# Set-up phase of the kernel: parameter loads merged into broadcast DMAs, the log-parameter loads given their own semaphore, and the sine step moved ahead of the token weights

A Trainium2 kernel in raw Bass, reviewed for correctness before it was run.

## The reference

~~~python
import numpy as np
import jax
import jax.numpy as jnp
def _softmax(x, axis=-1):
    return jax.nn.softmax(x, axis=axis)
def _gelu(x):
    return jax.nn.gelu(x, approximate=True)
def _silu(x):
    return jax.nn.silu(x)
def _sigmoid(x):
    return jax.nn.sigmoid(x)
def _layernorm(x, axis=-1, eps=1e-05):
    m = jnp.mean(x, axis=axis, keepdims=True)
    v = jnp.var(x, axis=axis, keepdims=True)
    return (x - m) / jnp.sqrt(v + eps)
def _scatter_add(tgt, idx, src, axis=0):
    return tgt.at[idx].add(src)
def _segment_sum(src, seg, n):
    return jax.ops.segment_sum(src, seg, n)
kernel_name = 'mk_vit_tower_d1_tok_img256_r4_666a66'
def setup_inputs(seed: int=0):
    np.random.seed(seed)
    _w = jnp.asarray
    def _rec_inputs():
        import jax
        import jax.numpy as jnp
        _rk = jax.random.key(seed)
        x = -0.000202321 + 1.00025 * jax.random.normal(jax.random.fold_in(_rk, 1), (8, 64, 56, 56), jnp.float32)
        return x
    x = _rec_inputs()
    def _L0_tok_setup():
        import jax, jax.numpy as jnp
        import numpy as np
        B, C, H, W = (8, 64, 56, 56)
        K = 3
        def _unfold3x3(x):
            b, c, h, w = x.shape
            xp = jnp.pad(x, ((0, 0), (0, 0), (1, 1), (1, 1)))
            patches = jnp.stack([xp[:, :, i:i + h, j:j + w] for i in range(K) for j in range(K)], axis=2)
            return patches.reshape(b, c * K * K, h * w).transpose(0, 2, 1)
        key = jax.random.key(seed)
        ks = jax.random.split(key, 8)
        d = C * K * K
        s1 = 1.0 / np.sqrt(d)
        s2 = 1.0 / np.sqrt(C)
        return {'x': jax.random.normal(ks[0], (B, C, H, W), jnp.float32), 'W1': jax.random.uniform(ks[1], (d, C), jnp.float32, -s1, s1), 'b1': jax.random.uniform(ks[2], (C,), jnp.float32, -s1, s1), 'W2': jax.random.uniform(ks[3], (C, d), jnp.float32, -s2, s2), 'b2': jax.random.uniform(ks[4], (d,), jnp.float32, -s2, s2), 'W3': jax.random.uniform(ks[5], (d, C), jnp.float32, -s1, s1), 'b3': jax.random.uniform(ks[6], (C,), jnp.float32, -s1, s1)}
    _L0_tok_all = _L0_tok_setup()
    _L0_tok_in = {k: v for k, v in _L0_tok_all.items() if k in ('W1', 'b1', 'W2', 'b2', 'W3', 'b3')}
    del _L0_tok_all
    def _L0_attn_setup():
        import jax, jax.numpy as jnp
        import numpy as np
        import math
        B_SZ, L_SEQ, IN_DIM, D_MODEL, OUT_DIM = (8, 1024, 64, 128, 64)
        RMIN, RMAX = (0.8, 0.99)
        def _reference_tuple_inner(inputs, nu_log, theta_log, gamma_log, B_re, B_im, C_re, C_im, D):
            skip = jnp.einsum('blh,dh->bld', inputs, D)
            L = inputs.shape[1]
            A = jnp.exp(jax.lax.complex(-jnp.exp(nu_log), jnp.exp(theta_log)))
            Bc = jax.lax.complex(B_re, B_im) * jnp.exp(gamma_log)[:, None]
            u = jnp.einsum('blh,dh->bld', inputs.astype(jnp.complex64), Bc)
            H = A[:, None] ** jnp.arange(L)
            n = 2 * L
            h_f = jnp.fft.fft(H, n=n, axis=1)
            u_f = jnp.fft.fft(u, n=n, axis=1)
            x = jnp.fft.ifft(u_f * h_f.T, axis=1)[:, :L]
            y = jnp.einsum('blh,nh->bln', x, jax.lax.complex(C_re, C_im)).real + skip
            return (x, y)
        key = jax.random.key(seed)
        ks = jax.random.split(key, 9)
        inputs = jax.random.normal(ks[0], (B_SZ, L_SEQ, IN_DIM), dtype=jnp.float32)
        u1 = jax.random.uniform(ks[1], (D_MODEL,), dtype=jnp.float32)
        u2 = jax.random.uniform(ks[2], (D_MODEL,), dtype=jnp.float32)
        nu_log = jnp.log(-0.5 * jnp.log(u1 * (RMAX + RMIN) * (RMAX - RMIN) + RMIN ** 2))
        theta_log = jnp.log(2 * math.pi * u2)
        gamma_log = jnp.sqrt(1.0 - jnp.exp(-jnp.exp(nu_log)) ** 2)
        B_re = jax.random.uniform(ks[3], (D_MODEL, IN_DIM), dtype=jnp.float32) / math.sqrt(2 * IN_DIM)
        B_im = jax.random.uniform(ks[4], (D_MODEL, IN_DIM), dtype=jnp.float32) / math.sqrt(2 * IN_DIM)
        C_re = jax.random.uniform(ks[5], (OUT_DIM, D_MODEL), dtype=jnp.float32) / math.sqrt(D_MODEL)
        C_im = jax.random.uniform(ks[6], (OUT_DIM, D_MODEL), dtype=jnp.float32) / math.sqrt(D_MODEL)
        D = jax.random.uniform(ks[7], (OUT_DIM, IN_DIM), dtype=jnp.float32) / math.sqrt(IN_DIM)
        return {'inputs': inputs, 'nu_log': nu_log, 'theta_log': theta_log, 'gamma_log': gamma_log, 'B_re': B_re, 'B_im': B_im, 'C_re': C_re, 'C_im': C_im, 'D': D}
    _L0_attn_all = _L0_attn_setup()
    _L0_attn_in = {k: v for k, v in _L0_attn_all.items() if k in ('nu_log', 'theta_log', 'gamma_log', 'B_re', 'B_im', 'C_re', 'C_im', 'D')}
    del _L0_attn_all
    def _L0_ffn_setup():
        import jax, jax.numpy as jnp
        import numpy as np
        BN_EPS = 0.001
        def _bn(h, g, b, m, v):
            return g * (h - m) * jax.lax.rsqrt(v + BN_EPS) + b
        key = jax.random.key(seed)
        ks = jax.random.split(key, 8)
        B, F, Df = (64, 64, 64)
        E, H, D = (8, 64, 64)
        s1 = 1.0 / np.sqrt(Df)
        s2 = 1.0 / np.sqrt(H)
        return {'x': jax.random.normal(ks[0], (B, F, Df), jnp.float32), 'Wr': jax.random.normal(ks[1], (Df, E), jnp.float32) * s1, 'br': jnp.zeros((E,), jnp.float32), 'W1': jax.random.normal(ks[2], (E, Df, H), jnp.float32) * s1, 'b1': jnp.zeros((E, H), jnp.float32), 'g1': jnp.ones((E, H), jnp.float32), 'be1': jnp.zeros((E, H), jnp.float32), 'm1': jnp.zeros((E, H), jnp.float32), 'v1': jnp.ones((E, H), jnp.float32), 'W2': jax.random.normal(ks[3], (E, H, H), jnp.float32) * s2, 'b2': jnp.zeros((E, H), jnp.float32), 'g2': jnp.ones((E, H), jnp.float32), 'be2': jnp.zeros((E, H), jnp.float32), 'm2': jnp.zeros((E, H), jnp.float32), 'v2': jnp.ones((E, H), jnp.float32), 'Wo': jax.random.normal(ks[4], (E, H, D), jnp.float32) * s2, 'bo': jnp.zeros((E, D), jnp.float32)}
    _L0_ffn_all = _L0_ffn_setup()
    _L0_ffn_in = {k: v for k, v in _L0_ffn_all.items() if k in ('Wr', 'br', 'W1', 'b1', 'g1', 'be1', 'm1', 'v1', 'W2', 'b2', 'g2', 'be2', 'm2', 'v2', 'Wo', 'bo')}
    del _L0_ffn_all
    return {'x': x, 'L0_tok_W1': _L0_tok_in['W1'], 'L0_tok_b1': _L0_tok_in['b1'], 'L0_tok_W2': _L0_tok_in['W2'], 'L0_tok_b2': _L0_tok_in['b2'], 'L0_tok_W3': _L0_tok_in['W3'], 'L0_tok_b3': _L0_tok_in['b3'], 'L0_attn_nu_log': _L0_attn_in['nu_log'], 'L0_attn_theta_log': _L0_attn_in['theta_log'], 'L0_attn_gamma_log': _L0_attn_in['gamma_log'], 'L0_attn_B_re': _L0_attn_in['B_re'], 'L0_attn_B_im': _L0_attn_in['B_im'], 'L0_attn_C_re': _L0_attn_in['C_re'], 'L0_attn_C_im': _L0_attn_in['C_im'], 'L0_attn_D': _L0_attn_in['D'], 'L0_ffn_Wr': _L0_ffn_in['Wr'], 'L0_ffn_br': _L0_ffn_in['br'], 'L0_ffn_W1': _L0_ffn_in['W1'], 'L0_ffn_b1': _L0_ffn_in['b1'], 'L0_ffn_g1': _L0_ffn_in['g1'], 'L0_ffn_be1': _L0_ffn_in['be1'], 'L0_ffn_m1': _L0_ffn_in['m1'], 'L0_ffn_v1': _L0_ffn_in['v1'], 'L0_ffn_W2': _L0_ffn_in['W2'], 'L0_ffn_b2': _L0_ffn_in['b2'], 'L0_ffn_g2': _L0_ffn_in['g2'], 'L0_ffn_be2': _L0_ffn_in['be2'], 'L0_ffn_m2': _L0_ffn_in['m2'], 'L0_ffn_v2': _L0_ffn_in['v2'], 'L0_ffn_Wo': _L0_ffn_in['Wo'], 'L0_ffn_bo': _L0_ffn_in['bo']}
def reference(x, L0_tok_W1, L0_tok_b1, L0_tok_W2, L0_tok_b2, L0_tok_W3, L0_tok_b3, L0_attn_nu_log, L0_attn_theta_log, L0_attn_gamma_log, L0_attn_B_re, L0_attn_B_im, L0_attn_C_re, L0_attn_C_im, L0_attn_D, L0_ffn_Wr, L0_ffn_br, L0_ffn_W1, L0_ffn_b1, L0_ffn_g1, L0_ffn_be1, L0_ffn_m1, L0_ffn_v1, L0_ffn_W2, L0_ffn_b2, L0_ffn_g2, L0_ffn_be2, L0_ffn_m2, L0_ffn_v2, L0_ffn_Wo, L0_ffn_bo):
    import jax
    import jax.numpy as jnp
    def _L0_tok_ref(x, W1, b1, W2, b2, W3, b3):
        import jax, jax.numpy as jnp
        import numpy as np
        B, C, H, W = (8, 64, 56, 56)
        K = 3
        def _unfold3x3(x):
            b, c, h, w = x.shape
            xp = jnp.pad(x, ((0, 0), (0, 0), (1, 1), (1, 1)))
            patches = jnp.stack([xp[:, :, i:i + h, j:j + w] for i in range(K) for j in range(K)], axis=2)
            return patches.reshape(b, c * K * K, h * w).transpose(0, 2, 1)
        t = _unfold3x3(x)
        h1 = jax.nn.relu(jnp.einsum('bld,dc->blc', t, W1) + b1)
        s = jax.nn.sigmoid(jnp.einsum('blc,cd->bld', h1, W2) + b2)
        out = jnp.einsum('bld,dc->blc', t * s, W3) + b3
        return out
    def _L0_attn_ref(inputs, nu_log, theta_log, gamma_log, B_re, B_im, C_re, C_im, D):
        import jax, jax.numpy as jnp
        import numpy as np
        import math
        B_SZ, L_SEQ, IN_DIM, D_MODEL, OUT_DIM = (8, 1024, 64, 128, 64)
        RMIN, RMAX = (0.8, 0.99)
        def _reference_tuple_inner(inputs, nu_log, theta_log, gamma_log, B_re, B_im, C_re, C_im, D):
            skip = jnp.einsum('blh,dh->bld', inputs, D)
            L = inputs.shape[1]
            A = jnp.exp(jax.lax.complex(-jnp.exp(nu_log), jnp.exp(theta_log)))
            Bc = jax.lax.complex(B_re, B_im) * jnp.exp(gamma_log)[:, None]
            u = jnp.einsum('blh,dh->bld', inputs.astype(jnp.complex64), Bc)
            H = A[:, None] ** jnp.arange(L)
            n = 2 * L
            h_f = jnp.fft.fft(H, n=n, axis=1)
            u_f = jnp.fft.fft(u, n=n, axis=1)
            x = jnp.fft.ifft(u_f * h_f.T, axis=1)[:, :L]
            y = jnp.einsum('blh,nh->bln', x, jax.lax.complex(C_re, C_im)).real + skip
            return (x, y)
        return _reference_tuple_inner(inputs, nu_log, theta_log, gamma_log, B_re, B_im, C_re, C_im, D)[1]
    def _L0_ffn_ref(x, Wr, br, W1, b1, g1, be1, m1, v1, W2, b2, g2, be2, m2, v2, Wo, bo):
        import jax, jax.numpy as jnp
        import numpy as np
        BN_EPS = 0.001
        def _bn(h, g, b, m, v):
            return g * (h - m) * jax.lax.rsqrt(v + BN_EPS) + b
        feat = jnp.mean(x, axis=0)
        w = jax.nn.softmax(feat @ Wr + br, axis=-1)
        h = jnp.einsum('bfd,edh->bfeh', x, W1) + b1
        h = jax.nn.relu(_bn(h, g1, be1, m1, v1))
        h = jnp.einsum('bfeh,ehk->bfek', h, W2) + b2
        h = jax.nn.relu(_bn(h, g2, be2, m2, v2))
        y = jnp.einsum('bfeh,ehd->bfed', h, Wo) + bo
        return jnp.einsum('bfed,fe->bfd', y, w)
    h = _L0_tok_ref(x, L0_tok_W1, L0_tok_b1, L0_tok_W2, L0_tok_b2, L0_tok_W3, L0_tok_b3)
    h = h + _L0_attn_ref(_layernorm(h, axis=-1), L0_attn_nu_log, L0_attn_theta_log, L0_attn_gamma_log, L0_attn_B_re, L0_attn_B_im, L0_attn_C_re, L0_attn_C_im, L0_attn_D)
    h = h + _L0_ffn_ref(_layernorm(h, axis=-1), L0_ffn_Wr, L0_ffn_br, L0_ffn_W1, L0_ffn_b1, L0_ffn_g1, L0_ffn_be1, L0_ffn_m1, L0_ffn_v1, L0_ffn_W2, L0_ffn_b2, L0_ffn_g2, L0_ffn_be2, L0_ffn_m2, L0_ffn_v2, L0_ffn_Wo, L0_ffn_bo)
    return h
_drawn_inputs = setup_inputs
def setup_inputs(seed=0):
    import zlib
    import numpy as np
    out = dict(_drawn_inputs(seed))
    spreads = {'L0_ffn_br': (0.0, 0.1),
     'L0_ffn_b1': (0.0, 0.328),
     'L0_ffn_g1': (1.0, 0.2),
     'L0_ffn_be1': (0.0, 0.312),
     'L0_ffn_m1': (0.0, 0.332),
     'L0_ffn_v1': (1.0, 0.555),
     'L0_ffn_b2': (0.0, 0.1),
     'L0_ffn_g2': (1.0, 0.2),
     'L0_ffn_be2': (0.0, 0.1),
     'L0_ffn_m2': (0.0, 0.1),
     'L0_ffn_v2': (1.0, 0.6),
     'L0_ffn_bo': (0.0, 0.1)}
    factors = {'L0_tok_b1': 8.0}
    for name, (base, spread) in spreads.items():
        noise = np.random.default_rng([zlib.crc32(name.encode()), seed]).standard_normal(out[name].shape)
        drawn = base * np.exp(spread * noise) if base else spread * noise
        out[name] = jnp.asarray(drawn.astype(out[name].dtype))
    for name, factor in factors.items():
        out[name] = (out[name] * factor).astype(out[name].dtype)
    return out
~~~

## The kernel before

This version passed the check below.

Parts that the change does not touch are left out, as marked.

~~~python
from contextlib import ExitStack
import concourse.bass as bass
from concourse import mybir
F32 = mybir.dt.float32
F32R = mybir.dt.float32r
I32 = mybir.dt.int32
ALU = mybir.AluOpType
ACT = mybir.ActivationFunctionType
AX_X = mybir.AxisListType.X
NB, C, HH, WW = 8, 64, 56, 56
PAIRS = HH // 2
TOK = NB * WW
TAPS = 9
NS = 128
T = 4
J = WW // T
BJ = NB * J
CH = 2 * J
NE = 8
NQ = NE // 2
LN_EPS = 1e-5
BN_EPS = 1e-3
FULL = 6
LAST = 5
GBANKS = 4
TURN_BACK_AT = 1
FILLS = 20
S_TILES = [("s", k) for k in range(9)]
L_TILES = [("l1", 0), ("l1", 1)]
# ... lines 30 to 33 left out
G_TILES = S_TILES + L_TILES
NG = len(G_TILES)
LAG = {"s": 1, "l1": 4, "l2": 4}
PER = {"s": 9, "l1": 8, "l2": 8}
CONST_AT = {"ident": (128, 0, 128), "center": (128, 128, 128), "emask": (32, 256, 8), "ehalf": (32, 264, 128),
            "pmask": (32, 392, 2), "dup8": (8, 394, 32)}
CONST_COLUMNS = 426
# ... lines 41 to 44 left out
def g_previous(it, parity, idx):
    bank, back, i = g_bank(parity, idx), 0, idx - 1
    while back < 3:
# ... lines 48 to 52 left out
        back, i = back + 1, NG - 1
    return None
def drive(eng, body, before=None):
    for it in range(FULL):
# ... lines 57 to 64 left out
def after(eng, sem, step, per=1, n=None):
    if valid(step):
        eng.wait_ge(sem, per * step + (per if n is None else n))
def middle(ap, axis, n):
    v = ap.unsqueeze(axis)
    shape = list(v.shape)
    shape[axis] = n
    return v.broadcast_to(shape)
def build(nc, d, out):
    with ExitStack() as ctx:
        def sb(name, shape, dt=F32):
            return ctx.enter_context(nc.sbuf_tensor(name, shape, dt))
        def sem(name):
            return ctx.enter_context(nc.semaphore(name))
        bank = [ctx.enter_context(nc.psum_tensor(f"bank{i}", [128, 512], F32)) for i in range(8)]
        B_HO, B_FY, B_T, B_M = 4, 5, 6, 7
        consts = sb("consts", [128, CONST_COLUMNS])
        def constant(name):
            rows, at, columns = CONST_AT[name]
            return consts[0:rows, at:at + columns]
        ident, center, emask, ehalf, pmask, dup8 = (constant(n) for n in CONST_AT)
        ehalf_r = sb("ehalf_r", [32, 128], F32R)
        w_conv = sb("w_conv", [128, 4, 128])
        w_convC = sb("w_convC", [128, 2, C])
        w_conv_hi = sb("w_conv_hi", [128, 3, 128], F32R)
        w_conv_lo = sb("w_conv_lo", [128, 3, 128], F32R)
        b1col = sb("b1col", [128, 1])
        w2raw = sb("w2raw", [128, C * TAPS])
        w_gate = sb("w_gate", [128, 8, 128])
        w_gate_hi = sb("w_gate_hi", [128, 8, 128], F32R)
        w_gate_lo = sb("w_gate_lo", [128, 8, 128], F32R)
        w_gateB = sb("w_gateB", [128, 128])
        b2raw = sb("b2raw", [128, TAPS])
        b2col = sb("b2col", [128, 9])
        w_mixA = sb("w_mixA", [128, 8, C])
        w_mixB = sb("w_mixB", [128, 128])
        b3col = sb("b3col", [128, 1])
        logs = sb("logs", [128, 3])
        exps = sb("exps", [128, 3])
        mags = sb("mags", [128, 2])
        ang = sb("ang", [128, 4, 2])
        trig = sb("trig", [128, 2])
        lam = sb("lam", [128, 3, T + 1])
        rot = sb("rot", [128, 2, CH + 2])
        stepper = sb("stepper", [128, 3, 7])
        nturn = sb("nturn", [128, 1])
        powers = sb("powers", [128, 3, 16])
        small = sb("small", [128, 32])
        small_i = sb("small_i", [128, 4], I32)
        b_raw = sb("b_raw", [128, 2, 2, C])
        g_in = sb("g_in", [128, T, 2, 128])
        w_in_hi = sb("w_in_hi", [128, 2, T, NS], F32R)
        w_in_lo = sb("w_in_lo", [128, 2, T, NS], F32R)
        c_raw = sb("c_raw", [C, 2, NS])
        d_raw = sb("d_raw", [C, 2, C])
        ct = sb("ct", [128, 3, C])
        w_st = sb("w_st", [128, 2, T, C])
# ... lines 122 to 132 left out
        w_l2 = sb("w_l2", [128, NQ, 128])
        w_l3 = sb("w_l3", [128, NQ, C])
        c1col = sb("c1col", [128, NQ])
        nc2col = sb("nc2col", [128, NQ])
        c2m = sb("c2m", [128, NQ, 32])
        bo_raw = sb("bo_raw", [8, C])
        w_cst = sb("w_cst", [32, 128])
        wr_raw = sb("wr_raw", [128, NE])
        w_rt = sb("w_rt", [128, 16])
        br_row = sb("br_row", [1, 2, NE])
        ones_row = sb("ones_row", [1, 128])
        halfpow = sb("halfpow", [112, 8])
# ... lines 145 to 168 left out
        h2 = sb("h2", [128, 2, TOK])
        fsum = sb("fsum", [128, WW])
        lmax = sb("lmax", [WW, 2])
        lsub = sb("lsub", [WW, 16])
        lexp = sb("lexp", [WW, 16])
        lsum = sb("lsum", [WW, 2])
        lrec = sb("lrec", [WW, 2])
        wfull = sb("wfull", [WW, 16])
        wtok = sb("wtok", [128, 32])
        wmask = sb("wmask", [32, 8, WW], F32R)
        wts = sb("wts", [32, WW])
        csts = sb("csts", [128, WW])
        h2c = sb("h2c", [128, TOK])
        wbs = sb("wbs", [128, 8, WW])
        z1 = sb("z1", [128, 4, TOK])
        z2 = sb("z2", [128, 4, TOK])
        fin = sb("fin", [128, TOK])
        ostage = sb("ostage", [BJ, 2, 2, T * C])
        (consts_in, tok_in, ssm_in, ffn_in, pads_zeroed, gate_assembled, tok_high, tok_weights, exps_ready, angles_ready, trig_ready, g_ready,
         win_turned, ct_turned, ct_ready, lag_made, ssm_weights, bnvar_ready, bnpow_ready,
         pcol_made, adiag_ready, arow_made, c2m_ready, cst_made, ffn_weights, dve_chain, x_split, xlo_ready,
         h1hi_ready, h1s_ready, wfull_ready, whi_ready, csts_ready, h2c_ready) = [sem(n) for n in (
             "consts_in", "tok_in", "ssm_in", "ffn_in", "pads_zeroed", "gate_assembled", "tok_high", "tok_weights", "exps_ready", "angles_ready", "trig_ready",
             "g_ready", "win_turned", "ct_turned", "ct_ready", "lag_made", "ssm_weights",
             "bnvar_ready", "bnpow_ready", "pcol_made", "adiag_ready", "arow_made", "c2m_ready", "cst_made", "ffn_weights", "dve_chain",
             "x_split", "xlo_ready", "h1hi_ready", "h1s_ready", "wfull_ready", "whi_ready", "csts_ready", "h2c_ready")]
        x_in = [sem("x_in0"), sem("x_in1")]
        stored = [sem("stored0"), sem("stored1")]
        (conv_done, h1_ready, s_done, gate_ready, gated_ready, mix_part, h_ready,
         ft_done, sq_ready, ssum_ready, var_ready, rstd_ready, xnt_ready, bt_done, xn_ready,
         u_done, m_ready, uin_ready, carry_a, carry_b, carry_ready, z_ready, n_ready, st_ready, y_done, h2_ready,
         fsum_ready, rt_done, lmax_ready, lsub_ready, lexp_ready, lsum_ready, lrec_ready, wtok_ready, wt_done, wmask_ready,
         wts_ready, wb_done, wbs_ready, l1_done, z1_ready, l2_done, z2_ready, l3_part, fin_ready,
         ot_done, out_ready) = [sem(n) for n in (
             "conv_done", "h1_ready", "s_done", "gate_ready", "gated_ready", "mix_part", "h_ready",
             "ft_done", "sq_ready", "ssum_ready", "var_ready", "rstd_ready", "xnt_ready", "bt_done", "xn_ready",
             "u_done", "m_ready", "uin_ready", "carry_a", "carry_b", "carry_ready", "z_ready", "n_ready", "st_ready", "y_done",
             "h2_ready", "fsum_ready", "rt_done", "lmax_ready", "lsub_ready", "lexp_ready", "lsum_ready", "lrec_ready", "wtok_ready",
             "wt_done", "wmask_ready", "wts_ready", "wb_done", "wbs_ready", "l1_done", "z1_ready", "l2_done",
             "z2_ready", "l3_part", "fin_ready", "ot_done", "out_ready")]
        ft_done = [ft_done, sem("ft_done2")]
        sq_ready = [sq_ready, sem("sq_ready2")]
        ssum_ready = [ssum_ready, sem("ssum_ready2")]
        var_ready = [var_ready, sem("var_ready2")]
        rstd_ready = [rstd_ready, sem("rstd_ready2")]
        xnt_ready = [xnt_ready, sem("xnt_ready2")]
        bt_done = [bt_done, sem("bt_done2")]
        xn_ready = [xn_ready, sem("xn_ready2")]
        xhi_ready = [sem("xhi_ready"), sem("xhi_ready2")]
        x_rows = d["x"].rearrange("b c (p q) w -> q p c b w", q=2)
        o_rows = out.rearrange("b (p q j t) c -> q p b j (t c)", q=2, j=J, t=T)
        w1v = d["L0_tok_W1"].rearrange("(c ki kj) n -> c ki kj n", ki=3, kj=3)
        w3v = d["L0_tok_W3"].rearrange("(c ki kj) n -> c ki kj n", ki=3, kj=3)
        halves = (slice(0, 64), slice(64, 128))
        other = (halves[1], halves[0])
        def gate_input(k, r):
            if k < 6:
                return xa[:, r, :, k // 2:k // 2 + WW]
            return xc[:, k - 6, r] if k < 8 else xb[:, r]
        loads = {"consts": 1, "tok": 28, "ssm": 0, "ffn": 0}
        block = ctx.enter_context(nc.Block())
        def x_arrived(eng, s, q):
            eng.wait_ge(x_in[q], 64 * s + (128 - 64 * q))
        @block.sync
        def _(sp):
            def load_x(s, q):
                if not valid(s):
                    return
                if not (isinstance(s, int) and s < 2):
                    after(sp, conv_done, s - 2)
                    after(sp, gated_ready, s - 2, 9)
                below = xz_view() if isinstance(s, int) and s == PAIRS - 1 else x_rows[0][s + 1]
                above = xz_view() if isinstance(s, int) and s == 0 else x_rows[1][s - 1]
                for half in range(2):
                    sp.dma_start(xa[halves[half], q, :, 1:WW + 1], x_rows[half][s]).then_inc(x_in[q], 16)
                    sp.dma_start(xb[halves[half], q, :, 0:WW - 1], (below, above)[half][:, :, 1:WW]).then_inc(x_in[q], 16)
                for par, row in ((0, above), (1, below)):
                    sp.dma_start(xc[0:64, par, q, :, 1:WW], row[:, :, 0:WW - 1]).then_inc(x_in[q], 16)
                    sp.dma_start(xc[64:128, par, q], row).then_inc(x_in[q], 16)
            def xz_view():
                return d["zeros"].rearrange("c (b w) -> c b w", b=NB)
            def ld(group, dst, src):
                loads[group] += 1
                sp.dma_start(dst, src).then_inc({"ssm": ssm_in, "ffn": ffn_in}[group], 16)
            for k, n in enumerate(("nu_log", "theta_log", "gamma_log")):
                ld("ssm", logs[:, k:k + 1], d[f"L0_attn_{n}"].rearrange("(c k) -> c k", k=1))
            for k, n in enumerate(("re", "im")):
                ld("ssm", c_raw[:, k, :], d[f"L0_attn_C_{n}"])
                for hf in range(2):
                    ld("ssm", b_raw[:, k, hf, :], d[f"L0_attn_B_{n}"])
            for k in range(2):
                ld("ssm", d_raw[:, k, :], d["L0_attn_D"])
            for s in range(2):
                load_x(s, s)
            for k, n in enumerate(("b1", "m1", "be1", "b2", "m2", "be2", "g1", "g2", "v1", "v2")):
                ld("ffn", praw[NQ * k:NQ * k + NQ, :], d[f"L0_ffn_{n}"].rearrange("(q e) h -> q (e h)", e=2))
            for hf in halves:
                ld("ffn", w_l1[hf, :].rearrange("p (e h) -> p e h", e=NE), d["L0_ffn_W1"].rearrange("e d h -> d e h"))
                ld("ffn", wr_raw[hf, :], d["L0_ffn_Wr"])
            w2v = d["L0_ffn_W2"].rearrange("(q e) h k -> e h q k", e=2)
            wov = d["L0_ffn_Wo"].rearrange("(q e) h k -> e h q k", e=2)
            for e in range(2):
                ld("ffn", w_l2[halves[e], :, halves[e]], w2v[e])
                ld("ffn", w_l3[halves[e]], wov[e])
            ld("ffn", bo_raw[:], d["L0_ffn_bo"])
            for k in range(2):
                ld("ffn", br_row[:, k, :], d["L0_ffn_br"].rearrange("(o e) -> o e", o=1))
            def store(s, q):
                if valid(s):
                    after(sp, out_ready, s)
                    for par in range(2):
                        sp.dma_start(o_rows[par][s], ostage[:, q, par, :]).then_inc(stored[q], 16)
            def body_io(it, q):
                s = it + 1
                if not isinstance(s, int) or s >= 2:
                    load_x(s, (q + 1) % 2)
                store(it - 5, (q + 1) % 2)
            for it in range(FULL):
                body_io(it, it % 2)
            with sp.Fori(0, (PAIRS - FULL) // 2 - 1) as i:
                for k in range(2):
                    body_io(2 * i + (FULL + k), (FULL + k) % 2)
            for it in range(PAIRS - 2, PAIRS + LAST + 1):
                body_io(it, it % 2)
            for q in range(2):
                sp.wait_ge(stored[q], 16 * PAIRS)
        @block.gpsimd
        def _(pool):
            fills = [(xa[:, :, :, 0:1], 0.0), (xa[:, :, :, WW + 1:WW + 2], 0.0), (xb[:, :, :, WW - 1:WW], 0.0),
# ... lines 298 to 301 left out
                     (u[:], 0.0), (halfpow[:], -0.5), (bnhalf[:], -0.5)]
            assert len(fills) == FILLS
            for k, (tile, value) in enumerate(fills):
                nc.gpsimd.memset(tile, value).then_inc(pads_zeroed, 1)
                pool.wait_ge(pads_zeroed, k + 1)
            pool.wait_ge(tok_in, 16 * loads["tok"])
            nc.gpsimd.tensor_scalar(w_mixB[:], w_mixB[:], 0.5, None, ALU.mult).then_inc(tok_weights, 1)
            nc.gpsimd.tensor_scalar(w_mixA[:], w_mixA[:], 0.5, None, ALU.mult).then_inc(tok_weights, 1)
            pool.wait_ge(tok_high, 1)
            nc.gpsimd.tensor_tensor(w_conv_lo[:], w_conv[:, 0:3], w_conv_hi[:].bitcast(F32), ALU.subtract)\
                .then_inc(tok_weights, 1)
            nc.gpsimd.tensor_tensor(w_gate_lo[:], w_gate[:], w_gate_hi[:].bitcast(F32), ALU.subtract)\
                .then_inc(tok_weights, 1)
            def batch_norms():
                pool.wait_ge(bnvar_ready, 1)
                nc.gpsimd.tensor_tensor(acol[:].rearrange("p a q -> p (a q)"),
                                        acol[:].rearrange("p a q -> p (a q)"), bnhalf[:], ALU.pow).then_inc(bnpow_ready, 1)
            def body(it, q):
# ... lines 320 to 336 left out
                    after(pool, n_ready, b, 2)
                    after(pool, y_done, b - 1)
                    nc.gpsimd.tensor_tensor(xst[:, 0:NB], n_cos[:, 0:NB], n_sin[:, NB:], ALU.subtract).then_inc(st_ready, 1)
                    nc.gpsimd.tensor_tensor(xst[:, NB:], n_cos[:, NB:], n_sin[:, 0:NB], ALU.add).then_inc(st_ready, 1)
                if valid(dd):
                    after(pool, csts_ready, dd)
                    after(pool, h2_ready, dd)
                    after(pool, fin_ready, dd - 1)
                    nc.gpsimd.tensor_tensor(h2c[:].rearrange("p (b w) -> p b w", b=NB),
                                            h2[:, q, :].rearrange("p (b w) -> p b w", b=NB), middle(csts[:], 1, NB),
                                            ALU.add).then_inc(h2c_ready, 1)
            drive(pool, body, {3: batch_norms})
        @block.scalar
        def _(act):
            tok_loads = []
            def ld(dst, src):
                tok_loads.append(act.dma_start(dst, src).then_inc(tok_in, 16))
            act.dma_start(consts[:], d["consts"]).then_inc(consts_in, 16)
            for hf in halves:
                ld(w2raw[hf, :], d["L0_tok_W2"])
                ld(b2raw[hf, :], d["L0_tok_b2"].rearrange("(c k) -> c k", k=TAPS))
                ld(b1col[hf, :], d["L0_tok_b1"].rearrange("(c k) -> c k", k=1))
            for half, col, ki in ((0, 0, 1), (0, 1, 0), (1, 0, 2), (1, 1, 1)):
                ld(w_conv[halves[half], 0:3, halves[col]], w1v[:, ki])
                ld(w_mixA[:, 0:6].rearrange("p (kj k) n -> p k kj n", k=2)[halves[half], col], w3v[:, ki])
            for par, ki in ((0, 0), (1, 2)):
                for kj in range(2):
                    ld(w_convC[halves[kj], par], w1v[:, ki, kj])
                    ld(w_mixA[halves[kj], 6 + par], w3v[:, ki, kj])
                ld(w_conv[other[par], 3, halves[par]], w1v[:, ki, 2])
                ld(w_mixB[other[par], halves[par]], w3v[:, ki, 2])
            for hf in halves:
                ld(b3col[hf, :], d["L0_tok_b3"].rearrange("(c k) -> c k", k=1))
            assert len(tok_loads) == loads["tok"]
            act.wait_ge(pads_zeroed, FILLS)
            act.wait_ge(tok_in, 16 * loads["tok"])
            w2t = w2raw[:].rearrange("p (c ki kj) -> p ki kj c", ki=3, kj=3)
            b2t = b2raw[:].rearrange("p (ki kj) -> p ki kj", ki=3)
            wg = w_gate[:, 0:6].rearrange("p (kj k) n -> p k kj n", k=2)
            b2o = b2col[:, 0:6].rearrange("p (kj k) -> p k kj", k=2)
            for par, col, ki in ((0, 0, 1), (0, 1, 2), (1, 0, 0), (1, 1, 1)):
                nc.scalar.copy(wg[:, par, :, halves[col]], w2t[:, ki])
                nc.scalar.activation(b2o[halves[col], par], b2t[halves[col], ki], ACT.Copy, scale=0.5)
            for par, ki in ((0, 0), (1, 2)):
                for kj in range(2):
                    nc.scalar.copy(w_gate[:, 6 + par, halves[kj]], w2t[:, ki, kj])
                    nc.scalar.activation(b2col[halves[kj], 6 + par:7 + par], b2t[halves[kj], ki, kj:kj + 1], ACT.Copy,
                                         scale=0.5)
                nc.scalar.activation(b2col[other[par], 8:9], b2t[other[par], ki, 2:3], ACT.Copy, scale=0.5)
                nc.scalar.copy(w_gateB[halves[par], other[par]], w2t[halves[par], ki, 2]).then_inc(gate_assembled, 1)
            act.wait_ge(gate_assembled, 2)
            nc.scalar.copy(w_conv_hi[:], w_conv[:, 0:3])
            nc.scalar.copy(w_gate_hi[:], w_gate[:]).then_inc(tok_high, 1)
            act.wait_ge(angles_ready, 1)
            nc.scalar.activation(trig[:], ang[:, 3, :], ACT.Sin).then_inc(trig_ready, 1)
            def square(ln, s, q):
                if valid(s):
                    after(act, ft_done[ln], s)
                    after(act, ssum_ready[ln], s - 1)
                    nc.scalar.activation(sq[:, ln, :], bank[B_T][0:BJ, :], ACT.Square).then_inc(sq_ready[ln], 1)
            def turned_back(ln, s, q, dst):
                if valid(s):
                    after(act, bt_done[ln], s)
                    for par in range(2):
                        v = bank[B_M][halves[par], 0:TOK].rearrange("p (t g) -> p g t", t=T)
                        nc.scalar.copy(dst[halves[par], q, par, :].rearrange("p (g t) -> p g t", t=T), v)\
                            .then_inc(xhi_ready[ln], 1)
            def body(it, q):
                c, a, b, y, dd, f = it, it - 1, it - 2, it - 3, it - 4, it - 5
                r = (q + 1) % 2
                def tanh(k):
                    if valid(a):
                        after(act, s_done, a, 9, k + 1)
                        after(act, gated_ready, a if k >= 4 else a - 1, 9, k - 3 if k >= 4 else k + 6)
                        g = bank[g_bank(q, k)][:, 0:TOK]
                        nc.scalar.activation(gate[:, k % 4, :], g, ACT.Tanh, bias=b2col[:, k:k + 1], scale=0.5)\
# ... lines 413 to 415 left out
                if valid(dd):
                    after(act, lsub_ready, dd)
                    after(act, lsum_ready, dd - 1)
                    nc.scalar.activation(lexp[:], lsub[:], ACT.Exp).then_inc(lexp_ready, 1)
                square(0, b, q)
                tanh(2)
                tanh(3)
                if valid(f):
                    after(act, ot_done, f)
                    if valid(f - 2):
                        act.wait_ge(stored[r], 32 * (((f - 2) if isinstance(f, int) else f - 2) // 2) + 32) \
                            if isinstance(f, int) else act.wait_ge(stored[r], 16 * (f - 2) + (32 if r == 0 else 16))
                    nc.scalar.copy(ostage[:, r].rearrange("p q (t c) -> p t q c", t=T),
                                   bank[B_FY][0:BJ, :].rearrange("p (t q c) -> p t q c", t=T, q=2)).then_inc(out_ready, 1)
                tanh(4)
                if valid(dd):
                    after(act, wb_done, dd)
                    after(act, z2_ready, dd - 1, 8)
                    nc.scalar.copy(wbs[:], bank[B_M][:, 0:TOK].rearrange("p (q x) -> p q x", q=8)).then_inc(wbs_ready, 1)
                    after(act, h2c_ready, dd - 1)
                    nc.scalar.copy(csts[:], bank[B_M][:, TOK:TOK + WW]).then_inc(csts_ready, 1)
                tanh(5)
                tanh(6)
                if valid(b):
                    after(act, y_done, b - 2)
                turned_back(0, b, q, xn1)
                square(1, y, r)
                tanh(7)
                tanh(8)
                if valid(c):
                    after(act, conv_done, c)
                    after(act, s_done, c - 2, 9)
                    for par in range(2):
                        nc.scalar.activation(h1s[halves[par], q, par, :], bank[B_FY][halves[par], 0:TOK], ACT.Relu,
                                             bias=b1col[halves[par], 0:1]).then_inc(h1hi_ready, 1)
                    nc.scalar.activation(h1[:, q, :], bank[B_FY][:, 0:TOK], ACT.Relu, bias=b1col[:, 0:1]).then_inc(h1_ready, 1)
                if valid(a):
                    after(act, mix_part, a, 9)
                    after(act, h2_ready, a - 2)
                    nc.scalar.activation(h[:, r, :], bank[B_HO][:, 0:TOK], ACT.Identity, bias=b3col[:, 0:1]).then_inc(h_ready, 1)
                for k in range(8):
                    if k == TURN_BACK_AT + 2 and valid(y):
                        after(act, l1_done, y - 2, 8)
                        turned_back(1, y, r, xn2)
                    if valid(dd):
                        after(act, l1_done, dd, 8, k + 1)
                        after(act, l2_done, dd if k >= 4 else dd - 1, 8, k - 3 if k >= 4 else k + 5)
                        g = bank[g_bank(q, G_TILES.index(("l1", k)))][:, 0:TOK]
                        nc.scalar.activation(z1[:, k % 4, :], g, ACT.Relu, bias=c1col[:, k // 2:k // 2 + 1])\
                            .then_inc(z1_ready, 1)
            drive(act, body, {4: lambda: act.wait_ge(ffn_weights, 1)})
        @block.vector
        def _(dve):
# ... lines 469 to 471 left out
                ins.then_inc(dve_chain, 1)
                dve.wait_ge(dve_chain, chain[0])
            V = nc.vector
            def exp_of(dst, x, width):
                n, p, sc = small[:, 0:width], small[:, 8:8 + width], small_i[:, 0:width]
                red = small[:, 16:16 + width]
                link(V.tensor_scalar(n, x, 1.4426950408889634, MAGIC, ALU.mult, ALU.add))
                link(V.tensor_scalar(n, n, MAGIC, None, ALU.subtract))
                link(V.tensor_scalar(n, n, -126.0, 127.0, ALU.max, ALU.min))
                link(V.scalar_tensor_tensor(red, n, -0.693145751953125, x, ALU.mult, ALU.add))
                link(V.scalar_tensor_tensor(red, n, -1.4286068203094172e-06, red, ALU.mult, ALU.add))
                link(V.tensor_scalar(p, red, 1.0 / 5040.0, None, ALU.mult))
                for f in (720.0, 120.0, 24.0, 6.0, 2.0, 1.0):
                    link(V.scalar_tensor_tensor(p, p, 1.0 / f, red, ALU.add, ALU.mult))
                link(V.tensor_scalar(p, p, 1.0, None, ALU.add))
                link(V.tensor_scalar(sc, n, 127.0, 8388608.0, ALU.add, ALU.mult))
                link(V.tensor_tensor(dst, p, sc.bitcast(F32), ALU.mult))
            TWO_PI_HI, TWO_PI_LO, MAGIC = 6.28125, 0.0019353071795864769, 12582912.0
            dve.wait_ge(ssm_in, 16 * loads["ssm"])
            exp_of(exps[:], logs[:], 3)
            link(V.tensor_scalar(small[:, 24:25], exps[:, 0:1], -1.0, None, ALU.mult))
            link(V.tensor_scalar(small[:, 25:26], exps[:, 0:1], -float(T), None, ALU.mult))
            exp_of(mags[:], small[:, 24:26], 2)
            link(V.tensor_copy(ang[:, 0, 0:1], exps[:, 1:2]))
            link(V.tensor_scalar(ang[:, 0, 1:2], exps[:, 1:2], 1.5707963267948966, None, ALU.add))
            link(V.tensor_scalar(ang[:, 1, :], ang[:, 0, :], 0.15915494309189535, MAGIC, ALU.mult, ALU.add))
            link(V.tensor_scalar(ang[:, 1, :], ang[:, 1, :], MAGIC, None, ALU.subtract))
            link(V.scalar_tensor_tensor(ang[:, 2, :], ang[:, 1, :], -TWO_PI_HI, ang[:, 0, :], ALU.mult, ALU.add))
            link(V.scalar_tensor_tensor(ang[:, 3, :], ang[:, 1, :], -TWO_PI_LO, ang[:, 2, :], ALU.mult, ALU.add))
            V.tensor_scalar(ang[:, 3, :], ang[:, 3, :], 3.1415925, -3.1415925, ALU.min, ALU.max).then_inc(angles_ready, 1)
            dve.wait_ge(trig_ready, 1)
            def first_term(at, x, s, w):
                return V.tensor_scalar(powers[:, 0:x.shape[1], at:at + w], x, s[0], None, ALU.mult)
            def second_term(dst, at, x, s, w):
                V.scalar_tensor_tensor(dst[:, 0], x[:, 1], s[2], powers[:, 0, at:at + w], ALU.mult, ALU.add)
                ins = V.scalar_tensor_tensor(dst[:, 1], x[:, 0], s[1], powers[:, 1, at:at + w], ALU.mult, ALU.add)
                if dst.shape[1] == 3:
                    ins = V.scalar_tensor_tensor(dst[:, 2], x[:, 0], s[2], powers[:, 2, at:at + w], ALU.mult, ALU.add)
                return ins
            def column(numbers, k):
                return [numbers[:, c, k:k + 1] for c in range(3)]
            V.memset(lam[:, 0, 0:1], 1.0)
            V.memset(lam[:, 1:3, 0:1], 0.0)
            V.memset(rot[:, 0, 1:2], 1.0)
            V.memset(rot[:, 1, 1:2], 0.0)
            V.memset(decay[:], 0.0)
            for first, m in ((lam[:, :, 1:2], mags[:, 0:1]), (stepper[:, :, 0:1], 1.0)):
                V.tensor_scalar(first[:, 0], trig[:, 1:2], m, None, ALU.mult)
                V.tensor_scalar(first[:, 1], trig[:, 0:1], m, None, ALU.mult)
                ins = V.tensor_scalar(first[:, 2], trig[:, 0:1], m, -1.0, ALU.mult, ALU.mult)
            link(ins)
            dv = decay[:].rearrange("p (g c) -> p g c", c=CH + 1)
            V.tensor_scalar(dv[:, :, 1:], dv[:, :, 1:], mags[:, 1:2], None, ALU.add)
            V.tensor_scalar(g_in[:, 0], b_raw[:].rearrange("p k a c -> p k (a c)"), exps[:, 2:3], None, ALU.mult)
            for m in range(1, 8):
                s, n = column(stepper, m - 1), 1 << max(m - 3, 0)
# ... lines 528 to 552 left out
            for k in range(1, T):
                for c, si in ((0, 2), (1, 1)):
                    ins = V.scalar_tensor_tensor(g_in[:, k, c], g_in[:, 0, 1 - c], lam[:, si, k:k + 1], g_in[:, k, c],
                                                 ALU.mult, ALU.add)
            ins.then_inc(g_ready, 1)
            dve.wait_ge(ct_turned, 1)
            V.tensor_copy(ct[:, 0, :], bank[2][:, 0:C])
# ... lines 560 to 579 left out
            def split(hi, lo, w):
                link(V.tensor_copy(hi, w))
                return V.tensor_tensor(lo, w, hi.bitcast(F32), ALU.subtract)
            def expert_weights():
                dve.wait_ge(ffn_in, 16 * loads["ffn"])
                dve.wait_ge(pcol_made, 1)
                link(V.tensor_copy(pcol[:].rearrange("p a q -> p (a q)"), bank[0][:, 0:40]))
                V.tensor_scalar(acol[:], pcol[:, 8:10], BN_EPS, None, ALU.add).then_inc(bnvar_ready, 1)
                dve.wait_ge(bnpow_ready, 1)
                link(V.tensor_tensor(acol[:], acol[:], pcol[:, 6:8], ALU.mult))
                dve.wait_ge(consts_in, 16 * loads["consts"])
                for k in range(2 * NQ):
                    V.tensor_scalar(adiag[:, k, :], ident, acol[:, k // NQ, k % NQ:k % NQ + 1], None, ALU.mult)
# ... lines 593 to 597 left out
                V.tensor_scalar(nc2col[:], pcol[:, 3], -1.0, None, ALU.mult)
                for e, hf in enumerate(halves):
                    for qq in range(NQ):
                        dst = c2m[hf, qq, :].rearrange("p (r e) -> p r e", r=4)[:, :, 2 * qq + e:2 * qq + e + 1]
                        V.tensor_copy(dst, middle(pcol[hf, 3, qq:qq + 1], 1, 4))
                for k, hf in enumerate(halves):
                    V.tensor_scalar(w_rt[hf, NE * k:NE * k + NE], wr_raw[hf, :], 1.0 / NB, None, ALU.mult)
                V.tensor_copy(ehalf_r[:], ehalf).then_inc(adiag_ready, 1)
                dve.wait_ge(arow_made, 2)
# ... lines 607 to 610 left out
                dve.wait_ge(cst_made, 1)
                for k, hf in enumerate(halves):
                    ins = V.tensor_scalar(w_cst[:, hf], bank[3][0:32, 0:C], pmask[:, k:k + 1], None, ALU.mult)
                ins.then_inc(ffn_weights, 1)
            hct = bank[B_T][0:BJ, :].rearrange("p (g c) -> p g c", c=C)
# ... lines 616 to 626 left out
            def normalise(ln, s):
                if valid(s):
                    after(dve, rstd_ready[ln], s)
                    after(dve, bt_done[ln], s - 1)
                    V.tensor_tensor(xnt[:, ln, :].rearrange("p (g c) -> p g c", c=C), hct, middle(rstd[:, ln, :], 2, C),
                                    ALU.mult).then_inc(xnt_ready[ln], 1)
            def body(it, q):
# ... lines 634 to 666 left out
                def softmax_weights():
                    if valid(dd):
                        after(dve, lrec_ready, dd)
                        after(dve, wt_done, dd - 1)
                        V.tensor_tensor(wfull[:].rearrange("p (r e) -> p r e", r=2), lexp[:].rearrange("p (r e) -> p r e", r=2),
                                        middle(lrec[:], 2, NE), ALU.mult).then_inc(wfull_ready, 1)
                def weights_high():
                    if valid(dd):
# ... lines 675 to 729 left out
                def expert(k):
                    if valid(dd):
# ... lines 732 to 736 left out
                        V.scalar_tensor_tensor(z2[:, k % 4, :].rearrange("p (b x) -> p b x", b=NB),
                                               g.rearrange("p (b x) -> p b x", b=NB), nc2col[:, k // 2:k // 2 + 1],
                                               middle(wbs[:, k, :], 1, NB), ALU.max, ALU.mult).then_inc(z2_ready, 1)
                if valid(b):
                    after(dve, uin_ready, b - 1, 2)
                    after(dve, u_done, b)
                    src = bank[B_T][:, 0:4 * BJ].rearrange("p (g c) -> p g c", c=CH)
                    for dst, tr in ((m_cos, 0), (m_sin, 1)):
                        V.tensor_tensor(dst[:], src, middle(rot[:, tr, 1:1 + CH], 1, 2 * NB), ALU.mult).then_inc(m_ready, 1)
                    if not (isinstance(b, int) and b == 0):
                        zl = z[:, :, CH:CH + 1].rearrange("p (k b) o -> p k (b o)", k=2)
# ... lines 748 to 783 left out
        def _(pe):
            def mm(dst, lhsT, rhs, start=True, stop=True):
                return nc.tensor.matmul(dst, lhsT, rhs, start=start, stop=stop, skip_group_check=True)
            pe.wait_ge(consts_in, 16 * loads["consts"])
            pe.wait_ge(ssm_in, 16 * loads["ssm"])
            for c in range(2):
                ins = nc.tensor.transpose(bank[2][:, C * c:C * c + C], c_raw[:, c, :], ident[0:C, 0:C])
            ins.then_inc(ct_turned, 1)
            pe.wait_ge(g_ready, 1)
            for k in range(T):
                for c in range(2):
# ... lines 795 to 805 left out
            ins.then_inc(lag_made, 1)
            pe.wait_ge(tok_weights, 4)
            pe.wait_ge(ssm_weights, 1)
            def expert_weights():
                after(pe, gate_ready, 1, 9)
                pe.wait_ge(ffn_in, 16 * loads["ffn"])
                nc.tensor.transpose(bank[0][:, 0:40], praw[:], ident[0:40, 0:40]).then_inc(pcol_made, 1)
                pe.wait_ge(adiag_ready, 1)
# ... lines 814 to 825 left out
            def body(it, q):
# ... lines 827 to 840 left out
                def mix_product(k):
# ... lines 842 to 848 left out
                    ins.then_inc(mix_part, 1)
                def turn(ln, s, src):
                    if not valid(s):
                        return
# ... lines 853 to 1004 left out
_INS = ["x", "L0_tok_W1", "L0_tok_b1", "L0_tok_W2", "L0_tok_b2", "L0_tok_W3", "L0_tok_b3",
# ... lines 1006 to 1023 left out
def kernel(**inputs):
# ... lines 1025 to 1032 left out
    for name, a in given.items():
        arrays[f"in_{name}_dram"] = a
        d[name] = nc.dram_tensor(f"in_{name}_dram", a.shape, _mybir.dt.from_np(a.dtype), kind="ExternalInput").ap()
    out = nc.dram_tensor("out_0_dram", (NB, HH * WW, C), F32, kind="ExternalOutput").ap()
# ... lines 1037 to 1040 left out
~~~

## The change

The change shortens the start of the kernel. Pairs of DMAs that fill both partition halves, or both copies, from one DRAM tensor become single DMAs whose source repeats through a zero-step dimension, walks two taps or, for `w_l3`, merges `(e h)`. The three log vectors get a semaphore of their own, so VectorE can start the exponentials and angles before the other state-space loads arrive. ScalarE computes the sine before it waits for pads and token weights, and VectorE takes its own wait on the pads.

~~~diff
--- before.py
+++ after.py
@@ -183,13 +183,13 @@
         z1 = sb("z1", [128, 4, TOK])
         z2 = sb("z2", [128, 4, TOK])
         fin = sb("fin", [128, TOK])
         ostage = sb("ostage", [BJ, 2, 2, T * C])
-        (consts_in, tok_in, ssm_in, ffn_in, pads_zeroed, gate_assembled, tok_high, tok_weights, exps_ready, angles_ready, trig_ready, g_ready,
+        (consts_in, tok_in, ssm_in, ffn_in, logs_in, pads_zeroed, gate_assembled, tok_high, tok_weights, exps_ready, angles_ready, trig_ready, g_ready,
          win_turned, ct_turned, ct_ready, lag_made, ssm_weights, bnvar_ready, bnpow_ready,
          pcol_made, adiag_ready, arow_made, c2m_ready, cst_made, ffn_weights, dve_chain, x_split, xlo_ready,
          h1hi_ready, h1s_ready, wfull_ready, whi_ready, csts_ready, h2c_ready) = [sem(n) for n in (
-             "consts_in", "tok_in", "ssm_in", "ffn_in", "pads_zeroed", "gate_assembled", "tok_high", "tok_weights", "exps_ready", "angles_ready", "trig_ready",
+             "consts_in", "tok_in", "ssm_in", "ffn_in", "logs_in", "pads_zeroed", "gate_assembled", "tok_high", "tok_weights", "exps_ready", "angles_ready", "trig_ready",
              "g_ready", "win_turned", "ct_turned", "ct_ready", "lag_made", "ssm_weights",
              "bnvar_ready", "bnpow_ready", "pcol_made", "adiag_ready", "arow_made", "c2m_ready", "cst_made", "ffn_weights", "dve_chain",
              "x_split", "xlo_ready", "h1hi_ready", "h1s_ready", "wfull_ready", "whi_ready", "csts_ready", "h2c_ready")]
         x_in = [sem("x_in0"), sem("x_in1")]
@@ -224,9 +224,11 @@
         def gate_input(k, r):
             if k < 6:
                 return xa[:, r, :, k // 2:k // 2 + WW]
             return xc[:, k - 6, r] if k < 8 else xb[:, r]
-        loads = {"consts": 1, "tok": 28, "ssm": 0, "ffn": 0}
+        loads = {"consts": 1, "tok": 20, "logs": 3, "ssm": 0, "ffn": 0}
+        def twice(src, axis=0):
+            return middle(src, axis, 2)
         block = ctx.enter_context(nc.Block())
         def x_arrived(eng, s, q):
             eng.wait_ge(x_in[q], 64 * s + (128 - 64 * q))
         @block.sync
@@ -250,30 +252,26 @@
             def ld(group, dst, src):
                 loads[group] += 1
                 sp.dma_start(dst, src).then_inc({"ssm": ssm_in, "ffn": ffn_in}[group], 16)
             for k, n in enumerate(("nu_log", "theta_log", "gamma_log")):
-                ld("ssm", logs[:, k:k + 1], d[f"L0_attn_{n}"].rearrange("(c k) -> c k", k=1))
+                sp.dma_start(logs[:, k:k + 1], d[f"L0_attn_{n}"].rearrange("(c k) -> c k", k=1)).then_inc(logs_in, 16)
             for k, n in enumerate(("re", "im")):
                 ld("ssm", c_raw[:, k, :], d[f"L0_attn_C_{n}"])
-                for hf in range(2):
-                    ld("ssm", b_raw[:, k, hf, :], d[f"L0_attn_B_{n}"])
-            for k in range(2):
-                ld("ssm", d_raw[:, k, :], d["L0_attn_D"])
+                ld("ssm", b_raw[:, k], twice(d[f"L0_attn_B_{n}"], 1))
+            ld("ssm", d_raw[:], twice(d["L0_attn_D"], 1))
             for s in range(2):
                 load_x(s, s)
             for k, n in enumerate(("b1", "m1", "be1", "b2", "m2", "be2", "g1", "g2", "v1", "v2")):
                 ld("ffn", praw[NQ * k:NQ * k + NQ, :], d[f"L0_ffn_{n}"].rearrange("(q e) h -> q (e h)", e=2))
             for hf in halves:
                 ld("ffn", w_l1[hf, :].rearrange("p (e h) -> p e h", e=NE), d["L0_ffn_W1"].rearrange("e d h -> d e h"))
-                ld("ffn", wr_raw[hf, :], d["L0_ffn_Wr"])
+            ld("ffn", wr_raw[:], twice(d["L0_ffn_Wr"]))
             w2v = d["L0_ffn_W2"].rearrange("(q e) h k -> e h q k", e=2)
-            wov = d["L0_ffn_Wo"].rearrange("(q e) h k -> e h q k", e=2)
             for e in range(2):
                 ld("ffn", w_l2[halves[e], :, halves[e]], w2v[e])
-                ld("ffn", w_l3[halves[e]], wov[e])
+            ld("ffn", w_l3[:], d["L0_ffn_Wo"].rearrange("(q e) h k -> (e h) q k", e=2))
             ld("ffn", bo_raw[:], d["L0_ffn_bo"])
-            for k in range(2):
-                ld("ffn", br_row[:, k, :], d["L0_ffn_br"].rearrange("(o e) -> o e", o=1))
+            ld("ffn", br_row[:], twice(d["L0_ffn_br"].rearrange("(o e) -> o e", o=1), 1))
             def store(s, q):
                 if valid(s):
                     after(sp, out_ready, s)
                     for par in range(2):
@@ -351,24 +349,23 @@
             tok_loads = []
             def ld(dst, src):
                 tok_loads.append(act.dma_start(dst, src).then_inc(tok_in, 16))
             act.dma_start(consts[:], d["consts"]).then_inc(consts_in, 16)
-            for hf in halves:
-                ld(w2raw[hf, :], d["L0_tok_W2"])
-                ld(b2raw[hf, :], d["L0_tok_b2"].rearrange("(c k) -> c k", k=TAPS))
-                ld(b1col[hf, :], d["L0_tok_b1"].rearrange("(c k) -> c k", k=1))
+            ld(w2raw[:], twice(d["L0_tok_W2"]))
+            ld(b2raw[:], twice(d["L0_tok_b2"].rearrange("(c k) -> c k", k=TAPS)))
+            ld(b1col[:], twice(d["L0_tok_b1"].rearrange("(c k) -> c k", k=1)))
+            ld(b3col[:], twice(d["L0_tok_b3"].rearrange("(c k) -> c k", k=1)))
             for half, col, ki in ((0, 0, 1), (0, 1, 0), (1, 0, 2), (1, 1, 1)):
                 ld(w_conv[halves[half], 0:3, halves[col]], w1v[:, ki])
                 ld(w_mixA[:, 0:6].rearrange("p (kj k) n -> p k kj n", k=2)[halves[half], col], w3v[:, ki])
             for par, ki in ((0, 0), (1, 2)):
-                for kj in range(2):
-                    ld(w_convC[halves[kj], par], w1v[:, ki, kj])
-                    ld(w_mixA[halves[kj], 6 + par], w3v[:, ki, kj])
+                ld(w_convC[:, par], w1v[:, ki, 0:2].rearrange("c kj n -> kj c n"))
+                ld(w_mixA[:, 6 + par], w3v[:, ki, 0:2].rearrange("c kj n -> kj c n"))
                 ld(w_conv[other[par], 3, halves[par]], w1v[:, ki, 2])
                 ld(w_mixB[other[par], halves[par]], w3v[:, ki, 2])
-            for hf in halves:
-                ld(b3col[hf, :], d["L0_tok_b3"].rearrange("(c k) -> c k", k=1))
             assert len(tok_loads) == loads["tok"]
+            act.wait_ge(angles_ready, 1)
+            nc.scalar.activation(trig[:], ang[:, 3, :], ACT.Sin).then_inc(trig_ready, 1)
             act.wait_ge(pads_zeroed, FILLS)
             act.wait_ge(tok_in, 16 * loads["tok"])
             w2t = w2raw[:].rearrange("p (c ki kj) -> p ki kj c", ki=3, kj=3)
             b2t = b2raw[:].rearrange("p (ki kj) -> p ki kj", ki=3)
@@ -386,10 +383,8 @@
                 nc.scalar.copy(w_gateB[halves[par], other[par]], w2t[halves[par], ki, 2]).then_inc(gate_assembled, 1)
             act.wait_ge(gate_assembled, 2)
             nc.scalar.copy(w_conv_hi[:], w_conv[:, 0:3])
             nc.scalar.copy(w_gate_hi[:], w_gate[:]).then_inc(tok_high, 1)
-            act.wait_ge(angles_ready, 1)
-            nc.scalar.activation(trig[:], ang[:, 3, :], ACT.Sin).then_inc(trig_ready, 1)
             def square(ln, s, q):
                 if valid(s):
                     after(act, ft_done[ln], s)
                     after(act, ssum_ready[ln], s - 1)
@@ -486,20 +481,22 @@
                 link(V.tensor_scalar(p, p, 1.0, None, ALU.add))
                 link(V.tensor_scalar(sc, n, 127.0, 8388608.0, ALU.add, ALU.mult))
                 link(V.tensor_tensor(dst, p, sc.bitcast(F32), ALU.mult))
             TWO_PI_HI, TWO_PI_LO, MAGIC = 6.28125, 0.0019353071795864769, 12582912.0
-            dve.wait_ge(ssm_in, 16 * loads["ssm"])
+            dve.wait_ge(logs_in, 16 * loads["logs"])
             exp_of(exps[:], logs[:], 3)
-            link(V.tensor_scalar(small[:, 24:25], exps[:, 0:1], -1.0, None, ALU.mult))
-            link(V.tensor_scalar(small[:, 25:26], exps[:, 0:1], -float(T), None, ALU.mult))
-            exp_of(mags[:], small[:, 24:26], 2)
-            link(V.tensor_copy(ang[:, 0, 0:1], exps[:, 1:2]))
+            V.tensor_copy(ang[:, 0, 0:1], exps[:, 1:2])
             link(V.tensor_scalar(ang[:, 0, 1:2], exps[:, 1:2], 1.5707963267948966, None, ALU.add))
             link(V.tensor_scalar(ang[:, 1, :], ang[:, 0, :], 0.15915494309189535, MAGIC, ALU.mult, ALU.add))
             link(V.tensor_scalar(ang[:, 1, :], ang[:, 1, :], MAGIC, None, ALU.subtract))
             link(V.scalar_tensor_tensor(ang[:, 2, :], ang[:, 1, :], -TWO_PI_HI, ang[:, 0, :], ALU.mult, ALU.add))
             link(V.scalar_tensor_tensor(ang[:, 3, :], ang[:, 1, :], -TWO_PI_LO, ang[:, 2, :], ALU.mult, ALU.add))
             V.tensor_scalar(ang[:, 3, :], ang[:, 3, :], 3.1415925, -3.1415925, ALU.min, ALU.max).then_inc(angles_ready, 1)
+            V.tensor_scalar(small[:, 24:25], exps[:, 0:1], -1.0, None, ALU.mult)
+            link(V.tensor_scalar(small[:, 25:26], exps[:, 0:1], -float(T), None, ALU.mult))
+            exp_of(mags[:], small[:, 24:26], 2)
+            dve.wait_ge(ssm_in, 16 * loads["ssm"])
+            dve.wait_ge(pads_zeroed, FILLS)
             dve.wait_ge(trig_ready, 1)
             def first_term(at, x, s, w):
                 return V.tensor_scalar(powers[:, 0:x.shape[1], at:at + w], x, s[0], None, ALU.mult)
             def second_term(dst, at, x, s, w):
~~~

## The check

The check is the build for the chip, then a run in the instruction-level simulator with its race detector on. The run must end, and the outputs must be finite and agree with the reference within bounds. The ways it can end:

A. it passes
B. a data race: two accesses to the same memory (SBUF, PSUM or DRAM) that nothing orders, a PSUM bank conflict among them
C. a semaphore race: a wait that different increments can meet, or an increment or clear that is not ordered with a wait and can change what the wait sees
D. deadlock or hang: instructions wait on each other for ever, whether the build finds the cycle, the simulator stops, or the run times out
E. NaN or inf turns up in an output or on the way
F. wrong values: finite, but they differ from the reference by more than the check allows
G. a read of memory that was never written or still holds another tile's data, or an access out of bounds
H. the build refuses the kernel: no space, an operand or instruction that the hardware rules do not allow, or a check of the builder such as low-precision accumulation
I. the chip stops the program with an error

## The review, before the run

**Ordering lost by moving the sine (deserves the least trust).** Before the change, `trig_ready` was raised after ScalarE had waited for `pads_zeroed`, `tok_in` and `gate_assembled`. VectorE therefore inherited all of these. Now ScalarE waits only for `angles_ready`, so each inherited edge needs a replacement.
- Pads: `dve.wait_ge(pads_zeroed, FILLS)` restores the edge before any later VectorE work, including its first access to `xa`, `xb` or `u`. What VectorE writes before that wait (`exps`, `small`, `small_i`, `ang`, `mags`) was also written before the old `trig_ready`.
- Token weights: GpSimd waits for all of `tok_in` and for `tok_high`, then raises `tok_weights` to 4. TensorE waits for 4 before the convolution. Any VectorE work behind `conv_done` or `s_done` is still ordered. No visible VectorE set-up line reads a token weight; the omitted set-up lines are the remaining risk.
- Constants: TensorE waits for `consts_in` before raising `ct_turned`, and VectorE waits for `ct_turned`. `expert_weights` waits for `consts_in` itself.
- ScalarE's own reads of `b1col`, `b2col` and `b3col` still follow its `tok_in` and `gate_assembled` waits.

**Deadlock.** SP issues the log loads first. VectorE raises `angles_ready` before it waits for `ssm_in`, `pads_zeroed` or `trig_ready`. ScalarE issues all its DMAs before waiting on `angles_ready`. GpSimd's fills depend on neither engine. There is no cycle.

**Counts.**
- `tok`: four broadcast loads, 4 × 2 in the first loop and 2 × 4 in the second give 20. This matches `"tok": 20` and the assert.
- `logs`: three DMAs of 16 meet the wait for 48.
- `ssm`: two `c_raw`, two `b_raw` and one `d_raw` give 5. `ld` counts them while the SP block is traced, before VectorE and TensorE use the number. `ffn` is counted the same way.
- Every wait is for the full total of its semaphore, so a mixture of partial completions cannot satisfy it early.

**VectorE chain.** `V.tensor_copy(ang[:, 0, 0:1], ...)` loses its `link`, but the next instruction is linked and writes the other column. The reader of `ang[:, 0, :]` comes after that wait. The passing version already relies on a later increment covering earlier VectorE instructions, as with the `lam` memsets before `link(ins)`. `small[:, 24:25]` and `small[:, 25:26]` follow the same pattern before `exp_of(mags[:], ...)`. That call's scratch was last used by fully linked instructions. `mags` is complete before `lam` and `decay` use it. `b_raw` is read after the moved `ssm_in` wait.

**Shapes and layout.**
- `twice(d["L0_tok_W2"])` is [2, 64, 576] against `w2raw[:]` at [128, 576]. The element order agrees: partition 64·r + c takes row c. `b2raw`, `b1col`, `b3col` and `wr_raw` follow the same rule.
- Unequal shapes with equal element counts are already used: the store sends `ostage` [112, 256] to `o_rows[par][s]` [8, 14, 256].
- The Trainium skill's "DMA: Bandwidth & Descriptors" allows a repeated source and forbids only a repeated destination. Its leading broadcast limits the engine count, which is a speed matter. Descriptor counts are far below the limit.
- `b_raw[:, k]`, `d_raw[:]` and `br_row[:]` match [128, 2, 64], [64, 2, 64] and [1, 2, 8].
- `w1v[:, ki, 0:2].rearrange("c kj n -> kj c n")` puts tap kj, channel c on partition 64·kj + c, as `halves[kj]` did. `w_mixA[:, 6 + par]` is the same.
- `"(q e) h k -> (e h) q k"`: e steps 4096 elements and h spans 64 × 64 = 4096, so the merge is legal. The result equals the two old `w_l3` halves.
- The destination bytes are the same union as before, so no new overlap with the fills arises.

**Numerics.** The arithmetic is unchanged, and the sine argument is still clamped.

**Space.** One semaphore is added to roughly a hundred, against the 256 on the core, of which some are reserved.

Chances: A 0.88, B 0.05, C 0.01, D 0.01, E 0.005, F 0.01, G 0.01, H 0.02, I 0.005.

Forecast: A

## The result

The version passed the check.

## An earlier try

An earlier version of this change failed with a data race:

~~~text
RaceCondition: Single-core race (core 0)
READ(xa) without proper synchronization with prior op WRITE(xa) which is Pool instruction #5, but this READ is only synchronized with Pool instructions through #4.
Prior Instruction I-299 :  PL Memset out=[dt.float32@xa_set:[[928, 128], [58, 16]]] mode=Const constant=0  update:S[pads_zeroed]++1
Current Instruction I-1564 : DVE TensorCopy wait:S[x_in0]>=128 out=[dt.float32r@xa_hi_set:[[464, 128], [1, 464]]] in=[dt.float32@xa_set:[[928, 128], [1, 464]]]  update:S[x_split]++1
~~~

From that version to this one:

~~~diff
--- before.py
+++ after.py
@@ -489,18 +489,19 @@
             link(V.tensor_scalar(ang[:, 1, :], ang[:, 0, :], 0.15915494309189535, MAGIC, ALU.mult, ALU.add))
             link(V.tensor_scalar(ang[:, 1, :], ang[:, 1, :], MAGIC, None, ALU.subtract))
             link(V.scalar_tensor_tensor(ang[:, 2, :], ang[:, 1, :], -TWO_PI_HI, ang[:, 0, :], ALU.mult, ALU.add))
             link(V.scalar_tensor_tensor(ang[:, 3, :], ang[:, 1, :], -TWO_PI_LO, ang[:, 2, :], ALU.mult, ALU.add))
             V.tensor_scalar(ang[:, 3, :], ang[:, 3, :], 3.1415925, -3.1415925, ALU.min, ALU.max).then_inc(angles_ready, 1)
             V.tensor_scalar(small[:, 24:25], exps[:, 0:1], -1.0, None, ALU.mult)
             link(V.tensor_scalar(small[:, 25:26], exps[:, 0:1], -float(T), None, ALU.mult))
             exp_of(mags[:], small[:, 24:26], 2)
             dve.wait_ge(ssm_in, 16 * loads["ssm"])
+            dve.wait_ge(pads_zeroed, FILLS)
             dve.wait_ge(trig_ready, 1)
             def first_term(at, x, s, w):
                 return V.tensor_scalar(powers[:, 0:x.shape[1], at:at + w], x, s[0], None, ALU.mult)
             def second_term(dst, at, x, s, w):
                 V.scalar_tensor_tensor(dst[:, 0], x[:, 1], s[2], powers[:, 0, at:at + w], ALU.mult, ALU.add)
                 ins = V.scalar_tensor_tensor(dst[:, 1], x[:, 0], s[1], powers[:, 1, at:at + w], ALU.mult, ALU.add)
                 if dst.shape[1] == 3:
                     ins = V.scalar_tensor_tensor(dst[:, 2], x[:, 0], s[2], powers[:, 2, at:at + w], ALU.mult, ALU.add)
                 return ins
~~~

## Which parts matter

Each of these was run through the same check:

- the change without its part at lines 363 to 391 (from `for kj in range(2):`) of the kernel before: was refused by the build ("AssertionError:  /   line 1037, in kernel: build(nc, d, out) /   line 347, in build: @block.scalar")
- the change without its part at lines 490 to 502 (from `dve.wait_ge(ssm_in, 16 * loads["ssm"])`) of the kernel before: failed with a data race ("RaceCondition: Single-core race (core 0) / READ(xa) without proper synchronization with prior op WRITE(xa) which is Pool instruction #5, but this READ is only synchronized with Pool instructions through #4. / Prior Instruction I-299 :  PL Memset out=[dt.float32@xa_set:[[928, 128], [58, 16]]] mode=Const constant=0  update:S[pads_zeroed]++1")

## Why

**Fill columns of `xa`.** This is the place the runs decide. GpSimd's memsets write columns 0 and WW + 1 of `xa`. The loads write only `xa[halves[half], q, :, 1:WW + 1]`. VectorE's copy into `xa_hi` reads 464 = 8 × 58 elements per partition, so it takes in the fill columns too. Its own wait, `x_in0 >= 128`, counts eight DMAs of 16, which SP issues without waiting for the fills, and therefore does not cover the fills.

In the kernel before, the edge from the fills was inherited. ScalarE waited for `pads_zeroed` at FILLS, later raised `trig_ready`, and VectorE waited for `trig_ready`. Moving the sine above `act.wait_ge(pads_zeroed, FILLS)` cuts that path. The line `dve.wait_ge(pads_zeroed, FILLS)` puts the edge back directly. There are 20 fills, each raising the semaphore by 1, and GpSimd waits for each before the next, so 20 means all are done.

The earlier try had every other part of the change and lacked this one line. It failed with the race between a memset of `xa` and the VectorE read. Adding the line made the check pass. The run with the whole VectorE part at lines 490 to 502 left out reported the same race, which fits, since the wait sits in that part.

**Token load count.** The new lines issue 4 + 8 + 8 = 20 loads, as `loads` says, and `assert len(tok_loads) == loads["tok"]` holds. Leaving out the part at lines 363 to 391 restores the old second loop (12 loads) and the two `b3col` loads, giving 26. That run ended in an AssertionError in `@block.scalar`. The message does not print the assertion, but the count points to this one. Without the assert, a `tok` number above the issued loads would leave ScalarE and GpSimd waiting for ever, and one below would let them start early (not run).

**Log vectors.** Three increments of 16 meet `dve.wait_ge(logs_in, 16 * loads["logs"])`, which stands before `exp_of(exps[:], logs[:], 3)`. `b_raw` is read only after the `ssm_in` wait, now lower down. Dropping that wait alone would have left `b_raw` unguarded at the `g_in[:, 0]` product (not run).

**Deadlock.** VectorE raises `angles_ready` before its waits for `ssm_in`, `pads_zeroed` and `trig_ready`. ScalarE has issued all its loads before it waits for `angles_ready`. GpSimd's fills wait for neither engine. Placing the `trig_ready` wait above the angle work would have closed a cycle (not run).

**Merged loads.** The sources doubled on axis 0 run in the same order as the destination's partitions, 64·r + c, and those doubled on axis 1 (`b_raw`, `d_raw`, `br_row`) have their destinations' shapes. The tap form `"c kj n -> kj c n"` matches `halves[kj]`, and `(e h)` matches `halves[e]`. The passing run compared the values that come of this. A transposed order such as `c kj n` would have kept the element count and mixed the taps (not run).

**What stays open.** The run with lines 490 to 502 left out also lacked the `logs_in` wait, yet the report names only `xa`. Whether the detector would flag the `logs` read, or treats an earlier DMA on the same queue as covered, is not settled. The reports say VectorE was ordered with GpSimd "through #4"; what gives that edge is not shown. The sine move was not run apart from the load changes.

## On a chip

The pass covers ordering and values in the simulator, and no chip run is shown. The Trainium skill's "DMA: Bandwidth & Descriptors" allows a source that repeats, but a leading broadcast of 2 confines a DMA to at most two engines, so whether the merged loads really shorten the start is open.

## The review in hindsight

The forecast was right. The deciding step was to ask what VectorE used to inherit through `trig_ready`, and to look for a replacement of each edge: "Pads: `dve.wait_ge(pads_zeroed, FILLS)` restores the edge". The earlier try shows that this was the one edge whose loss the detector reported.

The step could have been closed more tightly. The review did not say why the wait on `x_in` cannot stand in for the pads wait. The loads fill columns 1 to WW, while the fills own the two border columns, and SP issues the first loads without waiting for the fills, so the DMA count says nothing about them. That reasoning shows that the `x_in` wait cannot replace the line, and the earlier try shows that no other wait in the kernel did.

The count of 20 and its tie to the assert were worked out correctly, and the AssertionError of the run without lines 363 to 391 fits that count. The review also named the left-out VectorE set-up lines as its remaining risk, which was fair.

## What to carry to other kernels

When an instruction that raises a semaphore moves above its engine's other waits, list every edge that its waiters inherited through it and find a wait or another ordered path for each one still needed. A DMA's semaphore vouches for the bytes that DMA moved, not for another engine's writes that its issuing engine did not wait for: where another engine fills the borders of the same buffer, the reader needs an edge from that engine too. When loads are merged, recount the increments against the waits; an assert on the count turns a slip into a refusal at build.
